# A change to a kernel

A Trainium2 kernel in Tile for eight cores. Each change is traced through the code before it is run; then its result is given, and at the end why.

## The inputs

The reference program's inputs, by name, type and shape, before any split over the cores:

~~~text
x: bfloat16 [8, 512, 32, 32]
L0_conv_gn_w: bfloat16 [512]
L0_conv_gn_b: bfloat16 [512]
L0_conv_qkv_w: bfloat16 [1536, 512]
L0_conv_qkv_b: bfloat16 [1536]
L0_conv_proj_w: bfloat16 [512, 512]
L0_conv_proj_b: bfloat16 [512]
L1_conv_gn_w: bfloat16 [512]
L1_conv_gn_b: bfloat16 [512]
L1_conv_wq: bfloat16 [512, 512]
L1_conv_bq: bfloat16 [512]
L1_conv_wk: bfloat16 [512, 512]
L1_conv_bk: bfloat16 [512]
L1_conv_wv: bfloat16 [512, 512]
L1_conv_bv: bfloat16 [512]
L1_conv_wp: bfloat16 [512, 512]
L1_conv_bp: bfloat16 [512]
~~~

## The kernel

This version passes the check below. Parts that the changes do not touch are left out, as marked.

~~~python
import contextlib
import ml_dtypes
import numpy as np
from concourse import mybir
import concourse.bass as bass
from concourse.replica_groups import get_cc_xor_peer_info
from concourse.kernels.custom_comms.mesh import tile_mesh_allgather_device
F32 = mybir.dt.float32
BF16 = mybir.dt.bfloat16
I32 = mybir.dt.int32
I16 = mybir.dt.int16
ALU = mybir.AluOpType
ACTF = mybir.ActivationFunctionType
AX = mybir.AxisListType
EN = mybir.EngineType
G8 = [list(range(8))]
MAGIC = 12582912.0
EPS = 1e-5
R_LO, R_HI = 1e-30, 1e20
BLK = 256
NB = 4
BLOCKS = [256] * 4
SENDS = [(b, (c, c + 1)) for b in range(3) for c in (0, 2)] + [(3, (c,)) for c in range(4)]
UNITS = [(j, n0) for j in range(4) for n0 in range(0, 1024, 256)]
STEPS = [(u, s2) for u in UNITS for s2 in range(4)]
def input_shard_spec():
    c8 = ("core_a", "core_b", "hbm")
    return {
        "x": (c8, None, None, None),
        "L1_conv_wk": (None, c8),
        "L1_conv_wp": (c8, None),
    }
class Consts:
    pass
def setup_consts(tc, pool):
    nc = tc.nc
    K = Consts()
    idn = np.eye(128, dtype=np.float32)
    grp = np.kron(np.eye(8, dtype=np.float32), np.ones((16, 16), dtype=np.float32)) / 16.0
    K.tab = pool.tile([128, 256], F32, name="ctab")
# ... lines 41 to 44 left out
    K.idb = pool.tile([128, 128], BF16, name="idb")
# ... lines 46 to 51 left out
    K.tab2 = pool.tile([128, 134], F32, name="ctab2")
# ... lines 53 to 56 left out
    K.onesb = pool.tile([128, 128], BF16, name="onesb")
    K.onesf = pool.tile([128, 128], F32, name="onesf")
    K.e0 = pool.tile([128, 128], BF16, name="e0")
    K.grph = pool.tile([128, 128], F32, name="grph")
    nc.gpsimd.tensor_scalar(K.grph[:], K.grp, 0.5, None, op0=ALU.mult)
    return K
def fill_consts(tc, K):
    nc = tc.nc
    nc.gpsimd.dma_start(out=K.tab2[:], in_=K.tab2_src[:, :])
    nc.gpsimd.memset(K.onesb[:], 1.0)
    nc.gpsimd.memset(K.onesf[:], 1.0)
    nc.gpsimd.memset(K.e0[:], 0.0)
    nc.gpsimd.memset(K.e0[0:1, :], 1.0)
def gather_stats(tc, sp, st, n, tag):
    allst = sp.tile([128, 8, 2 * n], F32, name=f"allst{tag}")
    tile_mesh_allgather_device(tc, allst[:], st[:], "R p f -> S p R f", replica_groups=G8)
    return allst
def quant_params(tc, K, sp, ps, allst, n, tag):
    nc = tc.nc
    w = 2 * n
    red = sp.tile([128, w], F32, name=f"red{tag}")
    nc.vector.tensor_reduce(red[:], allst[:].rearrange("p r f -> p f r"), axis=AX.X, op=ALU.max)
    pt = ps.tile([128, 512], F32, name="pt", tag="ps")
    nc.tensor.transpose(pt[0:w, 0:128], red[:], K.idf)
    gm = sp.tile([w, 1], F32, name=f"gm{tag}")
    nc.vector.tensor_reduce(gm[:], pt[0:w, 0:128], axis=AX.X, op=ALU.max)
    yield
    pb = ps.tile([128, 512], F32, name="pb", tag="ps")
# ... lines 85 to 89 left out
    scale = sp.tile([128, n], F32, name=f"scale{tag}")
    inv = sp.tile([128, n], F32, name=f"inv{tag}")
    hi = sp.tile([128, n], F32, name=f"hi{tag}")
# ... lines 93 to 95 left out
    zr = sp.tile([128, n], F32, name=f"zr{tag}")
    lo = sp.tile([128, n], F32, name=f"lo{tag}")
# ... lines 98 to 102 left out
def group_affine_fast(tc, K, sp, pg, stats, avg, w, b, tag):
# ... lines 104 to 114 left out
    mean = sp.tile([128, 4], F32, name=f"mean{tag}")
    m2 = sp.tile([128, 4], F32, name=f"m2{tag}")
    var = sp.tile([128, 4], F32, name=f"var{tag}")
    mw = sp.tile([128, 4], F32, name=f"mw{tag}")
    rstd = sp.tile([128, 4], F32, name=f"rstd{tag}")
    sc = sp.tile([128, 4], F32, name=f"gsc{tag}")
    bi = sp.tile([128, 4], F32, name=f"gbi{tag}")
# ... lines 122 to 131 left out
def global_minmax(tc, K, sp, ps, st, n, tag):
    nc = tc.nc
    w = 2 * n
    allst = sp.tile([128, 8, w], F32, name=f"allst{tag}")
    tile_mesh_allgather_device(tc, allst[:], st[:], "R p f -> S p R f", replica_groups=G8)
    red = sp.tile([128, w], F32, name=f"red{tag}")
    nc.vector.tensor_reduce(red[:], allst[:].rearrange("p r f -> p f r"), axis=AX.X, op=ALU.max)
    pt = ps.tile([128, 512], F32, name="pt", tag="ps")
    nc.tensor.transpose(pt[0:w, 0:128], red[:], K.idf)
    gm = sp.tile([w, 1], F32, name=f"gm{tag}")
    nc.vector.tensor_reduce(gm[:], pt[0:w, 0:128], axis=AX.X, op=ALU.max)
    dg = sp.tile([w, w], F32, name=f"dg{tag}")
    nc.vector.tensor_scalar(dg[:], K.idf[0:w, 0:w], gm[:, 0:1], 0.0, op0=ALU.mult, op1=ALU.max)
    pb = ps.tile([128, 512], F32, name="pb", tag="ps")
    nc.tensor.matmul(pb[:, 0:w], lhsT=K.onesf[0:w, :], rhs=dg[:], start=True, stop=True)
    mm = sp.tile([128, w], F32, name=f"mm{tag}")
    nc.vector.tensor_copy(mm[:], pb[:, 0:w])
    scale = sp.tile([128, n], F32, name=f"scale{tag}")
    inv = sp.tile([128, n], F32, name=f"inv{tag}")
    hi = sp.tile([128, n], F32, name=f"hi{tag}")
# ... lines 152 to 154 left out
    zr = sp.tile([128, n], F32, name=f"zr{tag}")
# ... lines 156 to 159 left out
def group_affine(tc, K, sp, ps, mv, w, b, tag):
    nc = tc.nc
    pg = ps.tile([128, 512], F32, name="pg", tag="ps")
    nc.tensor.matmul(pg[:, 0:8], lhsT=K.grp, rhs=mv[:].rearrange("p t s -> p (t s)"), start=True, stop=True)
    gs = sp.tile([128, 4, 2], F32, name=f"gs{tag}")
    nc.vector.tensor_copy(gs[:], pg[:, 0:8].rearrange("p (t s) -> p t s", s=2))
    var = sp.tile([128, 4], F32, name=f"var{tag}")
# ... lines 167 to 169 left out
    rstd = sp.tile([128, 4], F32, name=f"rstd{tag}")
    nc.scalar.activation(rstd[:], var[:], ACTF.Exp, scale=-0.5)
    sc = sp.tile([128, 4], F32, name=f"gsc{tag}")
    bi = sp.tile([128, 4], F32, name=f"gbi{tag}")
# ... lines 174 to 177 left out
def body_safe(tc, ins, outs, K):
    safe = True
    nc = tc.nc
    PX = "s" if safe else "f"
    out = outs[0]
    PSUM = bass.MemoryType.PSUM
    big = tc.tile_pool(name=PX + "persist", bufs=1)
    with big as pp, tc.tile_pool(name=PX + "psc", bufs=2, space=PSUM) as psc, tc.tile_pool(
        name=PX + "ps", bufs=4, space=PSUM
    ) as ps:
        x1 = [pp.tile([128, 1024], F32, name=f"x1_{t}") for t in range(4)]
        fold = pp.tile([128, 8, 8, 64], BF16, name="fold")
        cols = pp.tile([128, 44], F32, name="cols")
        sm = pp
        st2 = pp.tile([128, 4, 2, 2], F32, name="st2")
        rall = pp.tile([128, 64], F32, name="rall")
        with tc.tile_pool(name=PX + "p1", bufs=1) as p1:
            xt = [p1.tile([128, 1024], BF16, name=f"xt{t}") for t in range(4)]
# ... lines 196 to 198 left out
            wn = [p1.tile([128, 4, 512], BF16, name=f"wn{i}") for i in range(3)]
# ... lines 200 to 204 left out
            vec = p1.tile([40, 128], BF16, name="vec")
# ... lines 206 to 223 left out
            vbc = p1.tile([128, 512], BF16, name="vbc")
# ... lines 225 to 228 left out
            pwn = p1.tile([128, 4, 512], BF16, name="pwn")
            nc.sync.dma_start(out=pwn[:], in_=ins["L0_conv_proj_w"].rearrange("(t p) c -> p t c", p=128))
            w1q = p1.tile([128, 4, 512], BF16, name="w1q")
            nc.sync.dma_start(out=w1q[:], in_=ins["L1_conv_wq"].rearrange("(t p) c -> p t c", p=128))
            w1v = p1.tile([128, 4, 512], BF16, name="w1v")
            nc.sync.dma_start(out=w1v[:], in_=ins["L1_conv_wv"].rearrange("(t p) c -> p t c", p=128))
            w1k = p1.tile([128, 4, 64], BF16, name="w1k")
            nc.sync.dma_start(out=w1k[:], in_=ins["L1_conv_wk"].rearrange("(t p) c -> p t c", p=128))
            w1p = p1.tile([64, 512], BF16, name="w1p")
            nc.sync.dma_start(out=w1p[:], in_=ins["L1_conv_wp"][:, :])
            pv = ps.tile([128, 512], BF16, name="pv", tag="ps")
# ... lines 240 to 242 left out
            bvec = p1.tile([128, 8], BF16, name="bvec")
            nc.scalar.copy(bvec[:], pv[:, 28:36])
            mv = sm.tile([128, 4, 2], F32, name="mv")
            for t in range(4):
                bs = p1.tile([128, 2, 6], F32, name=f"bs{t}")
# ... lines 248 to 250 left out
            m2 = sm.tile([128, 4], F32, name="m2")
# ... lines 252 to 254 left out
            h = [p1.tile([128, 1024], BF16, name=f"h{t}") for t in range(4)]
# ... lines 256 to 262 left out
            wT = [p1.tile([128, 4, 512], BF16, name=f"wT{i}") for i in range(3)]
            pT = p1.tile([128, 4, 512], BF16, name="pT")
            def transpose_w(dst, src, k, eng):
                pw = ps.tile([128, 512], BF16, name="pw", tag="ps")
                for j in range(4):
                    nc.tensor.transpose(pw[:, j * 128 : (j + 1) * 128], src[:, j, k * 128 : (k + 1) * 128], K.idb[:])
                if eng == "act":
                    nc.scalar.copy(dst[:, k, :], pw[:])
                else:
                    nc.vector.tensor_copy(dst[:, k, :], pw[:])
# ... lines 273 to 275 left out
            raw = [[p1.tile([128, 1024], BF16, name=f"raw{i}_{j}") for j in range(4)] for i in range(2)]
            st = sm.tile([128, 4], F32, name="stqk")
            for i in range(2):
                mx = p1.tile([128, 1024], BF16, name=f"mx{i}")
                mn = p1.tile([128, 1024], BF16, name=f"mn{i}")
                cb = (cqb, ckb)[i]
                for j in range(4):
                    pq = psc.tile([128, 1024], F32, name="pq", tag="sc")
# ... lines 284 to 306 left out
            escale = sm.tile([128, 1], F32, name="escale")
# ... lines 308 to 312 left out
            vraw = p1.tile([128, 8, 512], BF16, name="vraw")
            vmx = p1.tile([128, 512], BF16, name="vmx")
            vmn = p1.tile([128, 512], BF16, name="vmn")
            for s in range(8):
                pvv = ps.tile([128, 512], F32, name="pvv", tag="ps")
# ... lines 318 to 326 left out
            stv = sm.tile([128, 2], F32, name="stv")
# ... lines 328 to 330 left out
            q = [p1.tile([128, 1024], BF16, name=f"q{j}") for j in range(4)]
            kp = [p1.tile([128, 1024], BF16, name=f"kp{hd}") for hd in range(8)]
# ... lines 333 to 335 left out
            with tc.tile_pool(name=PX + "y", bufs=2) as yp:
                for j in range(4):
                    for i in (1, 0):
                        y = yp.tile([128, 1024], F32, name="y", tag="y")
# ... lines 340 to 346 left out
                va = p1.tile([128, 8, 8, 65], BF16, name="va")
                nc.gpsimd.memset(va[:, :, :, 64:65], 1.0)
                for s2 in range(4):
                    y = yp.tile([128, 1024], F32, name="y", tag="y")
# ... lines 351 to 363 left out
                w1pT = p1.tile([128, 4, 64], BF16, name="w1pT")
                pp_ = ps.tile([128, 512], BF16, name="pp_", tag="ps")
# ... lines 366 to 368 left out
                fmine = p1.tile([128, 8, 64], BF16, name="fmine")
                fbm = p1.tile([1, 2, 64], BF16, name="fbm")
                pf = ps.tile([128, 512], F32, name="pf", tag="ps")
                for kind in range(2):
                    L, R = ((w1q, w1k), (w1v, w1pT))[kind]
# ... lines 374 to 383 left out
                pf2 = ps.tile([128, 512], F32, name="pf2", tag="ps")
                for kind in range(2):
                    R = (w1k, w1pT)[kind]
# ... lines 387 to 398 left out
                fbp = p1.tile([128, 2, 64], BF16, name="fbp")
                fbg = p1.tile([128, 2, 8, 64], BF16, name="fbg")
# ... lines 401 to 405 left out
                pc = ps.tile([128, 512], F32, name="pc", tag="ps")
# ... lines 407 to 415 left out
                fcol = pp.tile([128, 8], F32, name="fcol")
                nc.vector.tensor_copy(fcol[:], pc[:, 0:8])
                nc.vector.tensor_tensor(fcol[:, 4:8], fcol[:, 4:8], cbp, op=ALU.add)
            with tc.tile_pool(name=PX + "att", bufs=2) as ap:
                PT = {}
                av = {}
                def scores_fast(u, s):
                    j, n = divmod(u, 2)
                    if s == 0:
                        PT[u] = ap.tile([128, 8, 2, 512], BF16, name="PT", tag="PT")
                    pq = psc.tile([128, 2, 512], F32, name="pq", tag="sc")
# ... lines 427 to 435 left out
                def scores_safe(u, c):
                    j, n = divmod(u, 2)
                    if c == 0:
                        PT[u] = ap.tile([128, 8, 2, 512], BF16, name="PT", tag="PT")
                    h2, tt = divmod(c, 4)
                    t = n * 4 + tt
                    pq = psc.tile([128, 1024], F32, name="pq", tag="sc")
# ... lines 443 to 451 left out
                def softmax_rows_T(pq, scale_ap, imm, dst):
                    rm = ap.tile([128, 1], F32, name="rm", tag="rm")
# ... lines 454 to 458 left out
                    pr = ap.tile([128, 1024], BF16, name="pr", tag="pr")
                    nc.scalar.activation(pr[:], pq[:], ACTF.Exp, bias=rm[:, 0:1], scale=scale_ap if imm is None else imm)
                    pt = ps.tile([128, 8, 128], BF16, name="ptr", tag="ps")
# ... lines 462 to 464 left out
                def av_chunk(u, c):
# ... lines 466 to 468 left out
                    if tt == 0:
                        av[u, h2] = ps.tile([128, 4, 65], F32, name="av", tag="ps")
# ... lines 471 to 480 left out
                def av_norm(u, h2):
                    if h2 == 0:
                        asb[u] = ap.tile([128, 4, 2, 64], BF16, name="asb", tag="asb")
                    a = av[u, h2]
                    rr = rall[:, (u * 2 + h2) * 4 : (u * 2 + h2) * 4 + 4]
                    nc.vector.reciprocal(rr, a[:, :, 64])
                    nc.vector.tensor_tensor(asb[u][:, :, h2, :], a[:, :, 0:64], rr.unsqueeze(2).broadcast_to([128, 4, 64]), op=ALU.mult)
                def proj_unit(u):
                    j, n = divmod(u, 2)
                    pt = ps.tile([128, 512], BF16, name="pta", tag="ps")
                    for tt in range(4):
                        nc.tensor.transpose(pt[:, tt * 128 : (tt + 1) * 128], asb[u][:, tt].rearrange("p h c -> p (h c)"), K.idb[:])
                    aT = ap.tile([128, 512], BF16, name="aT", tag="aT")
                    nc.vector.tensor_scalar(aT[:], pt[:], sv[:, 0:1], None, op0=ALU.mult)
                    for o in range(4):
                        pj = ps.tile([128, 512], F32, name="pj", tag="ps")
# ... lines 497 to 500 left out
                        else:
                            nc.vector.scalar_tensor_tensor(xs, pj[:], 1.0, xs, op0=ALU.mult, op1=ALU.add, accum_out=st2[:, o, n, 0:1])
                            junk = ap.tile([128, 512], BF16, name="junk", tag="junk")
# ... lines 504 to 519 left out
        mv1 = sm.tile([128, 4, 2], F32, name="mv1")
# ... lines 521 to 523 left out
        with tc.tile_pool(name=PX + "l1", bufs=1) as lp, tc.tile_pool(name=PX + "l1b", bufs=2) as lb:
            recv = [lp.tile([128, 8, 4, BLK], BF16, name=f"recv{b}") for b in range(NB)]
            h1 = [lp.tile([128, 1024], BF16, name=f"h1_{t}") for t in range(4)]
# ... lines 527 to 533 left out
            g = [lp.tile([128, 1024], BF16, name=f"g{t}") for t in range(4)]
            for i in range(4):
                pq = psc.tile([128, 1024], F32, name="pq", tag="sc")
# ... lines 537 to 549 left out
            vp = lp.tile([128, 8, 512], BF16, name="vp")
            for m in range(8):
                pvv = ps.tile([128, 512], F32, name="pvv", tag="ps")
# ... lines 553 to 567 left out
            fl = lp.tile([128, 2 * NB + 2], F32, name="fl")
            def l1_scores(b):
                P1[b] = lb.tile([128, 8, BLK], BF16, name="P1", tag="P1")
                n0 = b * BLK
                if not safe:
                    for mq in range(2):
                        pq = psc.tile([128, 4, BLK], F32, name="pq", tag="sc")
# ... lines 575 to 585 left out
                else:
                    for nt in range(BLK // 128):
                        nn = n0 + nt * 128
                        pq = psc.tile([128, 1024], F32, name="pq", tag="sc")
# ... lines 590 to 598 left out
                        rm = lb.tile([128, 1], F32, name="rm", tag="rm")
                        nc.vector.tensor_reduce(rm[:], pq[:], axis=AX.X, op=ALU.max)
                        nc.vector.tensor_scalar(rm[:], rm[:], -SC1, None, op0=ALU.mult)
                        pr = lb.tile([128, 1024], BF16, name="pr", tag="pr")
                        nc.scalar.activation(pr[:], pq[:], ACTF.Exp, bias=rm[:, 0:1], scale=SC1)
                        pt = ps.tile([128, 8, 128], BF16, name="ptr", tag="ps")
# ... lines 605 to 607 left out
                f4 = lb.tile([128, 4, BLK], BF16, name="f4", tag="f4")
# ... lines 609 to 611 left out
                rinv[b] = (lb.tile([128, BLK], F32, name="rinv", tag="rinv"), f4)
            def l1_out(b):
                n0 = b * BLK
                ri, f4 = rinv[b]
                pz = ps.tile([128, 512], F32, name="pz", tag="ps")
                nc.tensor.matmul(pz[:, 0:BLK], lhsT=K.onesb[:], rhs=f4[:, 0], start=True, stop=True)
                nc.vector.reciprocal(ri[:], pz[:, 0:BLK])
                ot = lb.tile([128, 4, BLK], BF16, name="ot", tag="ot")
                for cc2 in range(2):
                    po = ps.tile([128, 2, BLK], F32, name="po", tag="ps")
# ... lines 622 to 627 left out
                    tmp = lb.tile([128, 2, BLK], F32, name="tmp", tag="tmp")
# ... lines 629 to 644 left out
def body_fast(tc, ins, outs, K):
    nc = tc.nc
    out = outs[0]
    PSUM = bass.MemoryType.PSUM
    with tc.manual_schedule(engines={EN.PE, EN.Activation, EN.DVE}), tc.tile_pool(name="persist", bufs=1) as pp, tc.tile_pool(
        name="psc", bufs=2, space=PSUM
    ) as psc:
        x1 = [pp.tile([128, 1024], F32, name=f"x1_{t}") for t in range(4)]
        fold = pp.tile([128, 8, 8, 64], BF16, name="fold")
        colsG = pp.tile([128, 8], F32, name="colsG")
        colsA = pp.tile([128, 8], F32, name="colsA")
        colsB = pp.tile([128, 24], F32, name="colsB")
        fcol = pp.tile([128, 8], F32, name="fcol")
        st2 = pp.tile([128, 4, 4, 2], F32, name="st2")
        rall = pp.tile([128, 64], F32, name="rall")
# ... lines 660 to 663 left out
        warm = pp.tile([128, 512], BF16, name="warm")
        nc.vector.memset(warm[:], 0.0)
        def warm_pe(n):
            pw = psc.tile([128, 1024], F32, name="pwarm", tag="sc")
            for _ in range(n):
                nc.tensor.matmul(pw[:, 0:512], lhsT=warm[:, 0:128], rhs=warm[:], start=True, stop=True)
        with tc.tile_pool(name="p1", bufs=1) as p1, tc.tile_pool(name="ring", bufs=17) as rp, contextlib.ExitStack() as stack:
            raw = [[p1.tile([128, 1024], BF16, name=f"raw{i}_{j}") for j in range(4)] for i in range(2)]
            vraw = p1.tile([128, 8, 512], BF16, name="vraw")
            q = [p1.tile([128, 1024], BF16, name=f"q{j}") for j in range(4)]
            kp = [p1.tile([128, 1024], BF16, name=f"kp{hd}") for hd in range(4)]
            va = p1.tile([128, 8, 8, 65], BF16, name="va")
            pT = p1.tile([128, 4, 512], BF16, name="pT")
            fmine = p1.tile([128, 8, 64], BF16, name="fmine")
            fbp = p1.tile([128, 2, 64], BF16, name="fbp")
            fbg = p1.tile([128, 2, 8, 64], BF16, name="fbg")
            def quant1(y, src, inv, eng="dve"):
                if eng == "act":
                    nc.scalar.activation(y, src, ACTF.Copy, scale=inv)
                else:
                    nc.vector.tensor_scalar(y, src, inv, None, op0=ALU.mult)
            def quant2(dst, y, lo, hi):
                nc.vector.tensor_scalar(dst, y, hi, lo, op0=ALU.min, op1=ALU.max)
            p0 = stack.enter_context(tc.tile_pool(name="p0", bufs=1))
            ap = stack.enter_context(tc.tile_pool(name="att", bufs=2))
            with tc.tile_pool(name="ps", bufs=4, space=PSUM) as ps:
                xt = [p0.tile([128, 1024], BF16, name=f"xt{t}") for t in range(4)]
# ... lines 691 to 693 left out
                wn = [p0.tile([128, 4, 512], BF16, name=f"wn{i}") for i in range(3)]
                wv_ = ins["L0_conv_qkv_w"].rearrange("(j h t c) k -> t h c j k", h=2, t=3, c=64)
                vecG = p0.tile([8, 128], BF16, name="vecG")
                vecA = p0.tile([8, 128], BF16, name="vecA")
                vecB = p0.tile([24, 128], BF16, name="vecB")
                qb = ins["L0_conv_qkv_b"].rearrange("(j h t c) -> t j h c", h=2, t=3, c=64)
                def load_rows(dst, i, r):
                    d = dst[i * 4 : i * 4 + 4, :]
                    if len(r.shape) == 3:
                        d = d.rearrange("p (h c) -> p h c", h=2)
                    nc.gpsimd.dma_start(out=d, in_=r)
                def row4(name):
                    return ins[name].rearrange("(a b) -> a b", b=128)
# ... lines 707 to 714 left out
                vbc = p0.tile([128, 512], BF16, name="vbc")
# ... lines 716 to 723 left out
                w1q = p0.tile([128, 4, 512], BF16, name="w1q")
                nc.sync.dma_start(out=w1q[:], in_=ins["L1_conv_wq"].rearrange("(t p) c -> p t c", p=128))
                w1k = p0.tile([128, 4, 64], BF16, name="w1k")
                nc.sync.dma_start(out=w1k[:], in_=ins["L1_conv_wk"].rearrange("(t p) c -> p t c", p=128))
                w1p = p0.tile([64, 512], BF16, name="w1p")
                nc.sync.dma_start(out=w1p[:], in_=ins["L1_conv_wp"][:, :])
                w1v = p0.tile([128, 4, 512], BF16, name="w1v")
                nc.sync.dma_start(out=w1v[:], in_=ins["L1_conv_wv"].rearrange("(t p) c -> p t c", p=128))
                pwn = p0.tile([128, 4, 512], BF16, name="pwn")
# ... lines 733 to 735 left out
                wT = [p0.tile([128, 4, 512], BF16, name=f"wT{i}") for i in range(3)]
                def transpose_w_pe(src, k):
                    pw = ps.tile([128, 512], BF16, name="pw", tag="ps")
                    for j in range(4):
                        nc.tensor.transpose(pw[:, j * 128 : (j + 1) * 128], src[:, j, k * 128 : (k + 1) * 128], K.idb[:])
                    return pw
                def transpose_w(dst, src, k):
                    pw = transpose_w_pe(src, k)
                    nc.scalar.copy(dst[:, k, :], pw[:])
                def transpose_vec(vec, n):
                    pv = ps.tile([128, 512], BF16, name="pv", tag="ps")
                    nc.tensor.transpose(pv[:, 0:n], vec[:], K.idb[0:n, 0:n])
                    return pv
                mv = pp.tile([128, 4, 2], F32, name="mv")
                junk = p0.tile([128, 1024], BF16, name="junk0")
                mvh = pp.tile([128, 2], F32, name="mvh")
                for t in (0, 2, 3):
                    bs = p0.tile([128, 2, 6], F32, name=f"bs{t}")
# ... lines 754 to 766 left out
                pg = ps.tile([128, 512], F32, name="pg", tag="ps")
# ... lines 768 to 793 left out
                h = [p0.tile([128, 1024], BF16, name=f"h{t}") for t in range(4)]
# ... lines 795 to 798 left out
                stp = pp.tile([128, 4, 4], F32, name="stp")
                nc.vector.memset(stp[:, 1:4:2, 3:4], 0.0)
                def minmax_tree(mx, mn, w, cx, cn):
                    while w > 256:
                        w //= 2
                        nc.vector.tensor_tensor(mx[:, 0:w], mx[:, 0:w], mx[:, w : 2 * w], op=ALU.max)
                        nc.vector.tensor_tensor(mn[:, 0:w], mn[:, 0:w], mn[:, w : 2 * w], op=ALU.min)
                    nc.vector.tensor_reduce(cx, mx[:, 0:w], axis=AX.X, op=ALU.max)
                    nc.vector.tensor_reduce(cn, mn[:, 0:w], axis=AX.X, op=ALU.min, negate=True)
                def project_qk(i, between):
                    mx = p0.tile([128, 1024], BF16, name="mx", tag="mx")
                    mn = p0.tile([128, 1024], BF16, name="mn", tag="mn")
                    cb = (cqb, ckb)[i]
                    for j in range(4):
                        r = raw[i][j]
                        if i == 0 and j == 3:
                            for n in range(2):
                                sl = slice(n * 512, n * 512 + 512)
                                ph = ps.tile([128, 512], F32, name="ph", tag="ps")
# ... lines 818 to 827 left out
                        pq = psc.tile([128, 1024], F32, name="pq", tag="sc")
# ... lines 829 to 845 left out
                vmx = p0.tile([128, 1024], BF16, name="vmx")
                vmn = p0.tile([128, 1024], BF16, name="vmn")
                vv = vraw[:].rearrange("p (a b) c -> p a (b c)", b=2)
                def q_transposes(j):
                    for k in ((0, 1), (2,), (3,), ())[j]:
                        transpose_w(wT[0], wn[0], k)
# ... lines 852 to 854 left out
                bvec = p0.tile([128, 8], BF16, name="bvec")
# ... lines 856 to 858 left out
                def v_transposes(j):
                    transpose_w(wT[2], wn[2], j)
                    if j == 2:
                        transpose_w(wT[2], wn[2], 3)
                project_qk(0, v_transposes)
                stqk = pp.tile([128, 4], F32, name="stqk")
                nc.vector.tensor_reduce(stqk[:], stp[:], axis=AX.X, op=ALU.max)
                allqk = gather_stats(tc, pp, stqk, 2, "qk")
                w1pT = p0.tile([128, 4, 64], BF16, name="w1pT")
                def v_mm(s, ks):
                    pq, sl = vps[s]
                    for k in ks:
                        nc.tensor.matmul(pq[:, sl], lhsT=h[k][:, s * 128 : (s + 1) * 128], rhs=wT[2][:, k, :], start=k == 0, stop=False)
                def v_bias(s):
                    pq, sl = vps[s]
                    nc.tensor.matmul(pq[:, sl], lhsT=K.e0[:], rhs=vbc[:], start=False, stop=True)
                vps = {}
                def v_alloc(s2):
                    pq = psc.tile([128, 1024], F32, name="pq", tag="sc")
                    for b in range(2):
                        vps[2 * s2 + b] = (pq, slice(b * 512, b * 512 + 512))
                    return pq
# ... lines 881 to 885 left out
                pp_ = ps.tile([128, 512], BF16, name="pp_", tag="ps")
# ... lines 887 to 900 left out
                def quant_ops(j):
                    def y(i):
                        ya[i, j] = p1.tile([128, 1024], I16, name=f"y{i}", tag=f"y{i}")
                        quant1(ya[i, j][:], raw[i][j][:], iqk[:, i : i + 1])
                    def k2(c0=0, c1=1024):
                        quant2(kp[j][:, c0:c1], ya[1, j][:, c0:c1], lqk[:, 1:2], hqk[:, 1:2])
                    def q2(c0=0, c1=1024):
                        quant2(q[j][:, c0:c1], ya[0, j][:, c0:c1], lqk[:, 0:1], hqk[:, 0:1])
                    return y, k2, q2
# ... lines 910 to 915 left out
                escale = pp.tile([128, 1], F32, name="escale")
                nc.vector.scalar_tensor_tensor(escale[:], sqk[:, 0:1], 0.125, sqk[:, 1:2], op0=ALU.mult, op1=ALU.mult)
                PT = {}
                def scores(i):
                    (j, n0), s2 = STEPS[i]
                    pq = psc.tile([128, 2, 2, 256], F32, name="pq", tag="sc")
                    for b in range(2):
                        s = 2 * s2 + b
                        for h2 in range(2):
                            hs = slice(h2 * 64, h2 * 64 + 64)
                            nc.tensor.matmul(
                                pq[:, h2, b, :],
                                lhsT=kp[j][hs, s * 128 : (s + 1) * 128],
                                rhs=q[j][hs, n0 : n0 + 256],
                                start=True,
                                stop=True,
                            )
                    PT[i] = rp.tile([128, 2, 2, 256], BF16, name="PT", tag="PT")
                    nc.scalar.activation(PT[i][:], pq[:], ACTF.Exp, scale=ereg)
# ... lines 935 to 942 left out
                vmx2 = p0.tile([128, 512], BF16, name="vmx2")
                vmn2 = p0.tile([128, 512], BF16, name="vmn2")
                nc.vector.tensor_tensor(vmx[:], vv[:, 0], vv[:, 1], op=ALU.max)
                nc.vector.tensor_tensor(vmn[:], vv[:, 0], vv[:, 1], op=ALU.min)
                scores(0)
                nc.vector.tensor_tensor(vmx2[:], vraw[:, 4], vraw[:, 5], op=ALU.max)
                nc.vector.tensor_tensor(vmn2[:], vraw[:, 4], vraw[:, 5], op=ALU.min)
                for b in range(2):
                    ph = ps.tile([128, 512], F32, name="ph", tag="ps")
# ... lines 952 to 956 left out
                    nc.vector.tensor_tensor(vmx2[:], vmx2[:], vmx[:, b * 512 : b * 512 + 512], op=ALU.max)
                    nc.vector.tensor_tensor(vmn2[:], vmn2[:], vmn[:, b * 512 : b * 512 + 512], op=ALU.min)
                    nc.vector.tensor_tensor(vmx2[:], vmx2[:], vraw[:, 6 + b], op=ALU.max)
                    nc.vector.tensor_tensor(vmn2[:], vmn2[:], vraw[:, 6 + b], op=ALU.min)
                vmx, vmn = vmx2, vmn2
                stv = pp.tile([128, 2], F32, name="stv")
                minmax_tree(vmx, vmn, 512, stv[:, 0:1], stv[:, 1:2])
                allv = gather_stats(tc, pp, stv, 1, "v")
                q2(256)
            with tc.tile_pool(name="pav", bufs=2, space=PSUM) as pav, tc.tile_pool(name="pm", bufs=2, space=PSUM) as pm:
# ... lines 967 to 969 left out
                def av_step(i):
                    (j, n0), s2 = STEPS[i]
                    u = i // 4
                    if s2 == 0:
                        av[u] = pav.tile([128, 512], F32, name="av", tag="av")[:, 0:260].rearrange("p (m c) -> p m c", c=65)
                    for b in range(2):
                        for h2 in range(2):
                            for tt in range(2):
                                nc.tensor.matmul(
                                    av[u][:, tt * 2 + h2, :],
                                    lhsT=PT[i][:, h2, b, tt * 128 : (tt + 1) * 128],
                                    rhs=va[:, 2 * s2 + b, 2 * j + h2, :],
                                    start=s2 == 0 and b == 0 and tt == 0 and h2 == 0,
                                    stop=s2 == 3 and b == 1,
                                    skip_group_check=True,
                                )
                    if s2 == 3:
                        asb[u] = ap.tile([128, 4, 64], BF16, name="asb", tag="asb")
# ... lines 988 to 992 left out
                def proj_t(u):
                    pt = pm.tile([128, 512], BF16, name="pta", tag="pm")
                    for tt in range(2):
                        nc.tensor.transpose(
                            pt[:, tt * 128 : (tt + 1) * 128], asb[u][:, 2 * tt : 2 * tt + 2].rearrange("p h c -> p (h c)"), K.idb[:]
                        )
                    aT[u] = ap.tile([128, 256], BF16, name="aT", tag="aT")
                    if u >= 14:
                        nc.scalar.activation(aT[u][:], pt[:, 0:256], ACTF.Copy, scale=sv[:, 0:1])
                    else:
                        nc.vector.tensor_scalar(aT[u][:], pt[:, 0:256], sv[:, 0:1], None, op0=ALU.mult)
                def proj_o(u, o):
                    j, n0 = UNITS[u]
                    pj = pm.tile([128, 512], F32, name="pj", tag="pm")
                    nc.tensor.matmul(pj[:, 0:256], lhsT=pT[:, j, o * 128 : (o + 1) * 128], rhs=aT[u][:], start=True, stop=True)
                    xs = x1[o][:, n0 : n0 + 256]
                    if j < 3:
                        nc.vector.tensor_tensor(xs, pj[:, 0:256], xs, op=ALU.add)
                    else:
                        nc.vector.scalar_tensor_tensor(xs, pj[:, 0:256], 1.0, xs, op0=ALU.mult, op1=ALU.add, accum_out=st2[:, u - 12, o, 0:1])
                def squares(u, o, eng):
                    j, n0 = UNITS[u]
                    jk = ap.tile([128, 256], BF16, name="junk", tag=f"junk{eng}")
                    xs = x1[o][:, n0 : n0 + 256]
                    if eng == "act":
                        nc.scalar.activation(jk[:], xs, ACTF.Square, accum_out=st2[:, u - 12, o, 1:2])
                    else:
                        nc.vector.scalar_tensor_tensor(jk[:], xs, 1.0, xs, op0=ALU.mult, op1=ALU.mult, accum_out=st2[:, u - 12, o, 1:2])
                def v_quant():
                    yv = {}
                    def first(s2):
                        yv[s2] = ap.tile([128, 1024], I16, name="yv", tag="yv")
                        quant1(yv[s2][:], vv[:, s2], iv[:, 0:1])
                    def second(s2):
                        quant2(
                            va[:, 2 * s2 : 2 * s2 + 2, :, 0:64].rearrange("p a h c -> p (a h) c"),
                            yv[s2][:].rearrange("p (g c) -> p g c", c=64),
                            lv[:, 0:1],
                            hv[:, 0:1],
                        )
                    return first, second
                pfs = {}
                def fold_part(kind, c):
                    L, R = ((w1q, w1k), (w1v, w1pT))[kind]
                    if c == 0 and kind == 0:
                        pfs[0] = pm.tile([128, 512], F32, name="pf", tag="pm")
                    pf = pfs[0]
                    for d in range(4):
                        nc.tensor.matmul(
                            pf[:, (kind * 4 + c) * 64 : (kind * 4 + c + 1) * 64],
                            lhsT=L[:, d, c * 128 : (c + 1) * 128],
                            rhs=R[:, d, :],
                            start=d == 0,
                            stop=d == 3,
                        )
                def fold_bias():
                    pf2 = pm.tile([128, 512], F32, name="pf2", tag="pm")
                    for kind in range(2):
                        R = (w1k, w1pT)[kind]
# ... lines 1052 to 1060 left out
                def fold_send(pf2):
                    nc.vector.tensor_copy(fmine[:].rearrange("p a b -> p (a b)"), pfs[0][:])
                    nc.vector.tensor_copy(fbp[0:1].rearrange("p a b -> p (a b)"), pf2[0:1, 0:128])
                    tile_mesh_allgather_device(tc, fold[:], fmine[:], "R p k f -> S p k R f", replica_groups=G8)
                    tile_mesh_allgather_device(tc, fbg[:], fbp[:], "R p k f -> S p k R f", replica_groups=G8)
                def fold_cols():
                    pc = pm.tile([128, 512], F32, name="pc", tag="pm")
                    for kind in range(2):
                        for c in range(4):
                            nc.tensor.matmul(
                                pc[:, kind * 4 + c : kind * 4 + c + 1],
                                lhsT=fbg[0:1, kind, 2 * c : 2 * c + 2, :].rearrange("p r f -> p (r f)"),
                                rhs=K.onesb[0:1, 0:1],
                                start=True,
                                stop=True,
                            )
                    nc.vector.tensor_copy(fcol[:], pc[:, 0:8])
                    nc.vector.tensor_tensor(fcol[:, 4:8], fcol[:, 4:8], cbp, op=ALU.add)
                class TagPool:
                    def tile(self, *a, **k):
                        k["tag"] = "av"
                        return pav.tile(*a, **k)
                def proj_w_transpose(k):
                    pw = pm.tile([128, 512], BF16, name="pw", tag="pm")
                    for j in range(4):
                        nc.tensor.transpose(pw[:, j * 128 : (j + 1) * 128], pwn[:, j, k * 128 : (k + 1) * 128], K.idb[:])
                    nc.vector.tensor_copy(pT[:, k, :], pw[:])
                qv = quant_params(tc, K, pp, TagPool(), allv, 1, "v")
                N = len(STEPS)
                LAG = 16
                QV0 = 5
                AV0 = 7
                nav = 0
                pend = []
                sq = []
                def one_av(i):
                    nonlocal nav
                    av_step(nav)
                    nav += 1
                    if nav % 4 == 0:
                        pend.append((i + 1, nav // 4 - 1, None))
                def piece(i):
                    if not pend or pend[0][0] > i:
                        return 0
                    _, u, o = pend.pop(0)
                    if o is None:
                        proj_t(u)
                        pend.extend((i + 2, u, k) for k in range(4))
                    else:
                        proj_o(u, o)
                        if u >= 12:
                            sq.append((i + 2, u, o))
                    return 1
                def burst(i):
                    t = 0.0
                    for k in range(3):
                        t += 0.131 * piece(i)
                        if nav < min(N, i - 1, max(0, 2 * (i - AV0))) and t < 0.7:
                            one_av(i)
                            t += 0.267
                for i in range(N):
                    while nav <= i - LAG:
                        one_av(i)
                    if i > 2:
                        scores(i)
                    if i == QV0 + 1:
                        sv, iv = next(qv)
                        vq1, vq2 = v_quant()
                        vq1(0)
                        vq1(1)
                        lv, hv = next(qv)
                        for s2 in range(4):
                            vq2(s2)
                            if s2 < 2:
                                vq1(s2 + 2)
                    if i == QV0:
                        next(qv)
                    if i in (3, 4):
# ... lines 1139 to 1146 left out
                    for j, i0 in ((1, 10), (2, 24), (3, 40)):
                        if i0 <= i < i0 + 5:
                            y, k2, q2 = quant_ops(j)
                            (lambda: y(1), lambda: y(0), lambda: k2(0, 512), lambda: k2(512), q2)[i - i0]()
                    if i == 35:
                        fold_cols()
                    if i % 2 == 1:
                        burst(i)
                    if sq and sq[0][0] <= i:
                        squares(*sq.pop(0)[1:], "dve")
                        if sq and sq[0][0] <= i:
                            squares(*sq.pop(0)[1:], "dve")
                while nav < N:
                    one_av(N)
                for _, u, o in sq:
                    squares(u, o, "act")
                warm_pe(1)
                rest = []
                for _, u, o in pend:
                    if o is None:
                        proj_t(u)
                        warm_pe(1)
                        rest += [(u, k) for k in range(4)]
                    else:
                        rest.append((u, o))
                pg = pav.tile([128, 512], F32, name="pg", tag="av")
# ... lines 1173 to 1175 left out
                for u, o in rest:
                    proj_o(u, o)
                    warm_pe(1)
                for u, o in rest:
                    squares(u, o, "act")
                warm_pe(2)
                next(ga)
# ... lines 1183 to 1186 left out
        with tc.tile_pool(name="l1", bufs=1) as lp, tc.tile_pool(name="l1b", bufs=2) as lb, tc.tile_pool(
            name="ps1", bufs=4, space=PSUM
        ) as ps:
            NB = len(BLOCKS)
            starts = [sum(BLOCKS[:b]) for b in range(NB)]
            recv = [lp.tile([128, 8, len(cts), BLOCKS[b]], BF16, name=f"recv{i}") for i, (b, cts) in enumerate(SENDS)]
            h1 = [lp.tile([128, 1024], BF16, name=f"h1_{t}") for t in range(4)]
            for n in range(2):
                sl = slice(n * 512, n * 512 + 512)
                for t in range(4):
                    if t == 3 or (n == 1 and t == 2):
                        nc.scalar.activation(h1[t][:, sl], x1[t][:, sl], ACTF.Identity, bias=gbi1[:, t : t + 1], scale=gsc1[:, t : t + 1])
                    else:
                        nc.vector.tensor_scalar(h1[t][:, sl], x1[t][:, sl], gsc1[:, t : t + 1], gbi1[:, t : t + 1], op0=ALU.mult, op1=ALU.add)
            for t in range(4):
                nc.gpsimd.tensor_scalar(x1[t][:], x1[t][:], fcol[:, 4 + t : 5 + t], None, op0=ALU.add)
            g = [lp.tile([128, 1024], BF16, name=f"g{t}") for t in range(4)]
            for i0 in (0, 2):
                pgq = {i: psc.tile([128, 1024], F32, name="pq", tag="sc") for i in (i0, i0 + 1)}
# ... lines 1206 to 1220 left out
            vp = lp.tile([128, 8, 512], BF16, name="vp")
            def l1_v(m):
                pvv = ps.tile([128, 512], F32, name="pvv", tag="ps")
# ... lines 1224 to 1238 left out
            fl = lp.tile([128, 2 * NB], F32, name="fl")
            MB = max(BLOCKS)
            def l1_scores(b, sums=True):
                w = BLOCKS[b]
                n0 = starts[b]
                P1[b] = lb.tile([128, 8, MB], BF16, name="P1", tag="P1")
                per = min(1024 // w, 8)
                for mq in range(8 // per):
                    pq = psc.tile([128, 1024], F32, name="pq", tag="sc")
# ... lines 1248 to 1261 left out
                f4 = lb.tile([128, 4, MB], BF16, name="f4", tag="f4")
# ... lines 1263 to 1266 left out
            def l1_norm(b):
                w = BLOCKS[b]
                pz = ps.tile([128, 512], F32, name="pz", tag="ps")
                nc.tensor.matmul(pz[:, 0:w], lhsT=K.onesb[:], rhs=F4[b][:, 0, 0:w], start=True, stop=True)
                ri = lb.tile([128, MB], F32, name="rinv", tag="rinv")
                nc.scalar.activation(ri[:, 0:w], pz[:, 0:w], ACTF.Ln)
                nc.scalar.activation(ri[:, 0:w], ri[:, 0:w], ACTF.Exp, scale=-1.0)
                RI[b] = ri
            RI = {}
            PO = {}
            def l1_mm(b, cc2):
                w = BLOCKS[b]
                po = PO[b, cc2] = ps.tile([128, 2, 256], F32, name="po", tag="ps")
                for c, ct in enumerate(cc2):
                    for m in range(8):
                        nc.tensor.matmul(
                            po[:, c, 0:w], lhsT=vp[:, m, ct * 128 : (ct + 1) * 128], rhs=P1[b][:, m, 0:w], start=m == 0, stop=m == 7
                        )
            def l1_evac(b, cc2):
                w = BLOCKS[b]
                n0 = starts[b]
                nn = len(cc2)
                po = PO[b, cc2]
                ri = RI[b]
                ot = lb.tile([128, nn, w], BF16, name="ot", tag=f"ot{nn}", bufs=3)
                tmp = lb.tile([128, 2, MB], F32, name="tmp", tag="tmp")
                nc.vector.tensor_tensor(tmp[:, 0:nn, 0:w], po[:, 0:nn, 0:w], ri[:, 0:w].unsqueeze(1).broadcast_to([128, nn, w]), op=ALU.mult)
                for c, ct in enumerate(cc2):
                    nc.vector.tensor_tensor(ot[:, c, :], tmp[:, c, 0:w], x1[ct][:, n0 : n0 + w], op=ALU.add)
                return ot
            orr = out.rearrange("b c h w -> b c (h w)").rearrange("b (t p) n -> p b t n", p=128)
            gall = lp.tile([128, 8, 1], F32, name="gall")
            with tc.collective(replica_groups=G8, shared_outs=[r[:] for r in recv] + [gall[:]], sems=len(SENDS) + 1) as cc:
# ... lines 1300 to 1326 left out
                def out_part(i):
                    b, cts = SENDS[i]
                    l1_mm(b, cts)
                    if b not in RI:
                        l1_norm(b)
                    send(i, l1_evac(b, cts))
                def window(b):
                    w = BLOCKS[b]
                    nc.vector.tensor_reduce(fl[:, 2 * b : 2 * b + 1], RI[b][:, 0:w], axis=AX.X, op=ALU.max)
                    nc.vector.tensor_reduce(fl[:, 2 * b + 1 : 2 * b + 2], RI[b][:, 0:w], axis=AX.X, op=ALU.min)
# ... lines 1337 to 1355 left out
                mm_ = lp.tile([128, 4], F32, name="mm_")
# ... lines 1357 to 1359 left out
                good = lp.tile([128, 1], F32, name="good")
                nc.vector.scalar_tensor_tensor(good[:], mm_[:, 1:2], R_LO, mm_[:, 0:1], op0=ALU.is_ge, op1=ALU.mult)
                P = P1[3]
                w = BLOCKS[3]
                f2 = lb.tile([128, 2, MB], BF16, name="f2", tag="f4")
                nc.vector.tensor_tensor(f2[:], P[:, 0:2], P[:, 2:4], op=ALU.add)
                nc.vector.tensor_tensor(f2[:, 0], f2[:, 0], f2[:, 1], op=ALU.add)
                def last_mm(ct, ms):
                    for m in ms:
                        nc.tensor.matmul(
                            PO[3, (ct,)][:, 0, 0:w],
                            lhsT=vp[:, m, ct * 128 : (ct + 1) * 128],
                            rhs=P[:, m, 0:w],
                            start=m == 0,
                            stop=m == 7,
                        )
                for ct in range(4):
                    PO[3, (ct,)] = ps.tile([128, 2, 256], F32, name="po", tag="ps")
                    last_mm(ct, range(4))
                pz = psc.tile([128, 1024], F32, name="pz", tag="sc")
# ... lines 1380 to 1384 left out
                RI[3] = lb.tile([128, MB], F32, name="rinv", tag="rinv")
# ... lines 1386 to 1397 left out
            pfl = ps.tile([128, 512], F32, name="pfl", tag="ps")
            nc.tensor.matmul(pfl[0:1, 0:8], lhsT=K.onesf[:, 0:1], rhs=gall[:].rearrange("p r f -> p (r f)"), start=True, stop=True)
            fsum = lp.tile([1, 1], F32, name="fsum")
            nc.vector.tensor_reduce(fsum[:], pfl[0:1, 0:8], axis=AX.X, op=ALU.add)
            flag = pp.tile([1, 1], I32, name="flag")
# ... lines 1403 to 1405 left out
def kernel(tc, ins, outs):
    with tc.tile_pool(name="consts", bufs=1) as cp:
        K = setup_consts(tc, cp)
        bad = body_fast(tc, ins, outs, K)
        with tc.If(bad == 1, preferred_fallthrough_block=False):
            body_safe(tc, ins, outs, K)
~~~

## The check

Each version is built for the chip and then run in the instruction-level simulator with its race detector on. The run must end, and the outputs must be finite and agree with the reference within bounds. A version can fail by a data race, a semaphore race, a deadlock, NaN or inf, wrong values, a read of memory that it has not written, or a refusal by the build. The simulator fills memory that was never written with NaN and refuses most reads of bytes that still belong to an earlier tile. Tile gives a tile its slot at its first write; tiles of one tag take their slots in the order in which the code first writes them, while other ready work may be reordered; a deadlock over slots is found when the kernel is built. The race detector takes semaphore waits and drains, with what follows from them, as order. Queue order serves between TensorE's matmuls and transposes, except in the row-tile case below; on another engine it does not order a compute instruction's write after an earlier compute instruction's read, whatever the distance. It also counts as data races, when nothing orders them, two engines on one PSUM bank and 32-partition quadrant, reads included; two matmuls from different row tiles of one tiling mode into one bank and quadrant; and two Pool instructions in which different Q7 cores both read or both write the same 16 partitions, the cores being counted from each operand's start partition. A wait on an engine's compute instruction covers its earlier compute instructions. Most reads of SBUF or PSUM bytes last written under another tensor's name are refused, padding included.

## Change 1, to the kernel above

~~~diff
--- before.py
+++ after.py
@@ -956,13 +956,14 @@
                     scores(1 + b)
                     nc.vector.tensor_tensor(vmx2[:], vmx2[:], vmx[:, b * 512 : b * 512 + 512], op=ALU.max)
                     nc.vector.tensor_tensor(vmn2[:], vmn2[:], vmn[:, b * 512 : b * 512 + 512], op=ALU.min)
+                    if b == 1:
+                        q2(256)
                     nc.vector.tensor_tensor(vmx2[:], vmx2[:], vraw[:, 6 + b], op=ALU.max)
                     nc.vector.tensor_tensor(vmn2[:], vmn2[:], vraw[:, 6 + b], op=ALU.min)
                 vmx, vmn = vmx2, vmn2
                 stv = pp.tile([128, 2], F32, name="stv")
                 minmax_tree(vmx, vmn, 512, stv[:, 0:1], stv[:, 1:2])
                 allv = gather_stats(tc, pp, stv, 1, "v")
-                q2(256)
             with tc.tile_pool(name="pav", bufs=2, space=PSUM) as pav, tc.tile_pool(name="pm", bufs=2, space=PSUM) as pm:
                 av = {}
                 asb = {}
@@ -1112,12 +1113,10 @@
                             sq.append((i + 2, u, o))
                     return 1
                 def burst(i):
-                    t = 0.0
                     for k in range(3):
-                        t += 0.131 * piece(i)
-                        if nav < min(N, i - 1, max(0, 2 * (i - AV0))) and t < 0.7:
+                        if k < (3 if nav < i - 6 else 2) and nav < min(N, i - 1, i - AV0 if i < AV0 + 4 else N):
                             one_av(i)
-                            t += 0.267
+                        piece(i)
                 for i in range(N):
                     while nav <= i - LAG:
                         one_av(i)
@@ -1127,14 +1126,17 @@
                         sv, iv = next(qv)
                         vq1, vq2 = v_quant()
                         vq1(0)
-                        vq1(1)
                         lv, hv = next(qv)
                         for s2 in range(4):
                             vq2(s2)
-                            if s2 < 2:
-                                vq1(s2 + 2)
+                            if s2 < 3:
+                                vq1(s2 + 1)
                     if i == QV0:
                         next(qv)
+                    if 5 <= i <= 8:
+                        dummy = pm.tile([128, 512], F32, name="dummy", tag="pm")
+                        for _ in range(2):
+                            nc.tensor.matmul(dummy[:], lhsT=warm[:, 0:128], rhs=warm[:], start=True, stop=True)
                     if i in (3, 4):
                         for c in range((i - 3) * 4, (i - 2) * 4):
                             fold_part(c // 4, c % 4)
@@ -1160,6 +1162,12 @@
                     one_av(N)
                 for _, u, o in sq:
                     squares(u, o, "act")
+                for _, u, o in pend:
+                    if o is not None:
+                        proj_o(u, o)
+                        if u >= 12:
+                            squares(u, o, "act")
+                pend = [p for p in pend if p[2] is None]
                 warm_pe(1)
                 rest = []
                 for _, u, o in pend:
~~~

### Trace

1. The diff, in order.
 - `q2(256)` moves into the b == 1 trip, ahead of the last vmx2/vmn2 merges; touches q[0][:, 256:1024], ya[0, 0], lqk, hqk.
 - `burst` loses its time budget; an av step now precedes `piece`, under new limits on nav.
 - `vq1`/`vq2` are interleaved one by one; tag yv (2 slots) and va.
 - `dummy` at i = 5..8: four new PSUM tiles in tag pm (2 slots, one bank each), two matmuls each, never read.
 - Tail: pending `proj_o` entries are issued before the pending `proj_t` ones; touches pm, aT, asb, x1, st2.

2. Does the moved q2 change what any score reads? `quant2(q[j][:, c0:c1], ya[0, j][:, c0:c1], ...)` with c0 = 256 writes columns 256 up. `scores(1 + b)` with i = 1, 2, like scores(0), has UNITS[0] = (0, 0) and reads q[0][:, 0:256]. Columns 256:512 are first read by scores(4), in the main loop, after the write. The operands are the ones the old call used, already written there: `q2` is bound before both places and nothing printed in between rebinds it. Tile tracks the dependency. Closed.

3. vq order: vq1(0); then vq2(0), vq1(1), vq2(1), vq1(2), vq2(2), vq1(3), vq2(3). `if s2 < 3` makes all four first halves, each before its second. At vq1(2), yv[0] was last read by vq2(0), earlier on the same engine's list, so two slots suffice. iv comes from the `next(qv)` before vq1(0), and lv, hv from the next one before vq2(0). All of va is written at i = 6.

4. dummy: lhsT `warm[:, 0:128]` and rhs `warm[:]` are BF16 and memset; the output is 512 F32 columns, exactly one 2 KiB bank. Both matmuls have start=True and nobody reads the result. The tile is released by its own two matmuls, so it never waits for a reader. What else holds pm at i = 5? pf, from i = 3 until fold_send; pf2 lies between fold_bias and fold_send. The lines that call these two are left out. With pf alone held, dummy takes the second slot and gives it back. If pf2 were also held across the dummy, its wait would be for the vector copies of fold_send; the call order cannot be read, so no fault follows. quant_params uses tag av through TagPool, so its tiles do not compete. PE queue order serves between dummy and its neighbours in a bank; evacuations are ordered by Tile's slot release.

5. nav by hand; burst runs at odd i only.
 - i = 7: limit min(64, 6, 0) = 0, none.
 - i = 9: limit 2, nav 0→2.
 - i = 11: nav 2→5 (k = 2 allowed since 4 < 5); unit 0 closes, pend gets (12, 0, None).
 - i = 13: nav 5→7; proj_t(0), its four outputs due at 15.
 - i = 15: 7→9; unit 1 closes; outputs 0, 1, 2 of unit 0.
 - i = 17: 9→11; output 3, then proj_t(1).
 From here nav = i − 6 after each burst. Unit u closes at 11 + 4u, its proj_t runs at 13 + 4u, its outputs at 15 + 4u (three) and 17 + 4u (the last).
 - i = 63: 55→57; unit 13 closes; outputs 0..2 of unit 12.
 The index is always below i − 1, so PT[nav] exists; scores(i) needs PT slot i − 17 of the 17-slot ring, freed since nav stays above i − 17. The first av step, at i = 9, follows va at i = 6. No pile-up in the loop: asb[u+2] is written at 19 + 4u, after proj_t(u); aT[u]'s last reader precedes proj_t(u+1).

6. The tail. pend is [o3 of 12, T13]; `while nav < N` runs steps 57..63, closes units 14 and 15 and leaves [o3 of 12, T13, T14, T15]. Three asb tiles (13, 14, 15) now meet a tag with bufs=2, and asb[15] is written before proj_t(13) in the code. Is that a deadlock?

7. Follow the engines in their own program order. asb[15]'s write waits for the transposes of proj_t(13). On PE, after step 63, come proj_o(12, 3), warm_pe(1) and proj_t(13).
 - proj_o(12, 3) needs one pm slot: pj(12, 1)'s, evacuated on VectorE during i = 63, before the blocked write.
 - warm_pe needs a psc slot, freed by the earlier score exponentials.
 - pta(13) needs the other pm slot, that of pj(12, 2), also evacuated at i = 63. asb[13] was written at i = 63.
 So PE needs nothing from behind asb[15]'s write; the transposes release asb[13] and the write goes ahead. The av_step lines that write asb are partly left out, but a write on any engine waits for PE only.

8. aT also has two slots for units 13, 14, 15. aT[15], on ScalarE (u >= 14), waits for aT[13]'s readers, proj_o(13, 0..3), which are later on PE. pta(15) holds one pm slot meanwhile; pta(14) is freed by aT[14], ahead on ScalarE. The four pj of unit 13 pass through that one slot, each evacuated on VectorE. Then aT[15] is copied. Running the old burst by hand gives a tail of [o2, o3 of 13, T14, T15], the same three aT tiles with the same wait, resolved there by the same engine orders. pg needs an av slot, freed by unit 14's normalisation; the lines between pg and `for u, o in rest` are left out.

9. Are all statistics written? st2 index u − 12: unit 12's outputs 0..2 are in sq and get `squares(u, o, "act")`; output 3 goes through the new loop, which calls proj_o and squares. `rest` holds 13, 14, 15 × 4, each with proj_o and squares. All 16 entries are filled once, before the `next(ga)` after warm_pe(2). Could the left-out first part of the affine read unit 13 early? In the old tail proj_o(13, 2) and (13, 3) also came after pg, so a complete unit 13 was not available there before either. x1 updates still go in unit order per o.

10. Weighing. No printed line gives a wrong operand, a missing write or an unordered access. The riskiest new access is the write of asb[15] with two older tiles still in the tag; it closes on `nc.tensor.transpose(` in proj_t(13), which PE reaches without any result queued behind that write. The residual risk is a build-time slot deadlock there, or at dummy beside the unseen fold calls. The forecast is a pass.

Verdict before the run: it passes the check (chance of passing: 77 in 100).

### Result

The version passed the check.

## Why change 1 passed

A near version deadlocked:

~~~text
concourse.bass_interp.DeadlockException: Deadlock detected!
Tile aT_2050 (needed by I-2051, InstActivation from kernel.py::1002) is waiting for a slot of tag 'aT' (without tag= or offset=, a tile's tag is its name) of pool 'att' (bufs=2); all of that tag's slots are held by aT_1924, aT_2043.
Tile pj_2062 (needed by I-2063, InstMatmult from kernel.py::1008) is waiting for a slot of tag 'pm' of pool 'pm' (bufs=2); all of that tag's slots are held by pta_2047, pta_2054.
If the tiles on a line above must be live at the same time, raise bufs= for their tag or give some of them another tag.
[cut]
~~~

From that version to this one:

~~~diff
--- before.py
+++ after.py
@@ -1163,4 +1163,10 @@
                 for _, u, o in sq:
                     squares(u, o, "act")
+                for _, u, o in pend:
+                    if o is not None:
+                        proj_o(u, o)
+                        if u >= 12:
+                            squares(u, o, "act")
+                pend = [p for p in pend if p[2] is None]
                 warm_pe(1)
                 rest = []
~~~

The place most likely to break is the tail. After `while nav < N`, `pend` holds output 3 of unit 12, then the transposes of 13, 14 and 15. Tags `aT` and `pm` have `bufs=2`.

The new loop issues `proj_o(u, o)` for the leftover output before any tail transpose. That is the last read of aT[12], so aT[13] and aT[14] get the slots. aT[15] waits for unit 13's outputs. pta of 15 holds one `pm` slot meanwhile, and unit 13's `pj` tiles pass through the other.

The near version lacks that loop, so the output goes to `rest`, behind all three transposes. Its message fits: aT_2050, needed by an InstActivation (so `u >= 14`, by position unit 14), finds both slots held by aT_1924 and aT_2043, likely units 12 and 13. pj_2062, likely unit 12's last output, finds `pm` held by pta_2047 and pta_2054, likely units 14 and 15. Each waits for the other.

The deciding rule, from the task's statement of Tile and the message: a tag's slots are granted in the order in which the code first writes its tiles, and a tile that is still to be read holds its slot until its last reader.

On a chip. No chip run of this version is shown, and a pass in the simulator leaves that open.

The trace in hindsight. Step 7 decided it by placing `proj_o(12, 3)` first on PE, but it used this only for asb. No step says that this read frees aT[12]; step 8 counts "two slots for units 13, 14, 15" and passes over it, and step 10 ranks asb[15] as riskiest.

Step 8's "a tail of [o2, o3 of 13, T14, T15]" holds on a recount: the old burst issues the transpose of 13 at i = 59 and outputs 0 and 1 of 13 at i = 63, where nav reaches 62. The wait of aT[15] on aT[13] stands.

Step 3 is too wide in "All of va is written at i = 6": `vq2` writes columns 0:64 only, and the write of column 64, which `av_step` also reads, is not among the printed lines of `body_fast`.

Steps 4, 7, 8 and 9 leaned partly on left-out lines. The pass settles the doubts over `dummy` and over asb in the build.

To carry over. When a schedule change alters which items remain pending at a loop's end, list that remainder and check, for each two-slot tag, that the oldest tile's last reader is issued before later tiles fill the slots which that reader itself needs.
